# A change to a kernel

A Trainium2 kernel in raw Bass. Each change is traced through the code before it is run; then its result is given, and at the end why.

## The inputs

From the reference program:

~~~python
kernel_name = 'mk_audio_tower_d1_tok_audfeat1024_r4_69e794'
~~~

The reference program's inputs, by name, type and shape:

~~~text
x: float32 [32, 750, 256]
L0_tok_h0: float32 [8]
L0_attn_Wk: float32 [256, 256]
L0_attn_Wr: float32 [256, 256]
L0_attn_Wo: float32 [256, 256]
L0_attn_time_decay: float32 [256]
L0_attn_time_first: float32 [256]
L0_ffn_router_w: float32 [256, 8]
L0_ffn_router_b: float32 [8]
L0_ffn_W1: float32 [8, 256, 1024]
L0_ffn_b1: float32 [8, 1024]
L0_ffn_W2: float32 [8, 1024, 256]
L0_ffn_b2: float32 [8, 256]
~~~

## The kernel

This version passes the check below. Parts that the changes do not touch are left out, as marked.

~~~python
from contextlib import ExitStack
import concourse.bass as bass
from concourse import mybir
ALU = mybir.AluOpType
ACT = mybir.ActivationFunctionType
F32 = mybir.dt.float32
F32R = mybir.dt.float32r
BF16 = mybir.dt.bfloat16
I32 = mybir.dt.int32
U32 = mybir.dt.uint32
AX = mybir.AxisListType
P = 128
B, T_IN, C = 32, 750, 256
# ... lines 14 to 19 left out
HC = C // P
SEQ = 2 * HC
TP = T + 1
REST = T - P
# ... lines 24 to 32 left out
PAIR_TOK = 2 * T
E, FF = 8, 1024
# ... lines 35 to 44 left out
ROW = C + 3
# ... lines 46 to 50 left out
WROW = 2 * FF + FC * C + FC
PIECE = (2 * FF + FC * C) // FC
W2AT, B1AT = 2 * FF, 2 * FF + FC * C
# ... lines 54 to 61 left out
SETUP = BAND1 + BAND2 + (K_FIRST * P + K_REST * REST) + R * C + LIST // P // FILL * LW + 3 * C
# ... lines 63 to 65 left out
class Pair:
    def __init__(self, q):
        self.q, self.s = q, q % 2
    def at(self, per_pair, more=0):
        return self.q * per_pair + more
    def slot_at(self, per_use, more=0):
        return self.q // 2 * per_use + more
# ... lines 73 to 77 left out
class Tables:
    def __init__(self, nc, ctx):
# ... lines 80 to 86 left out
        self.ident = sb("ident", [P, P])
        self.h = sb("h", [P, 3 * PAIRS, C])
# ... lines 89 to 92 left out
        with nc.sbuf_tensor("frames", [P, 4 * NKI * C], F32) as self.frames, nc.sbuf_tensor("setup", [P, SETUP], F32) as self.setup:
# ... lines 94 to 96 left out
        assert B1AT + 2 * HC * TS == 4 * NKI * C and B1AT <= SETUP
# ... lines 98 to 104 left out
        def sem(name):
            return ctx.enter_context(nc.semaphore(name))
        self.idx_ready = sem("idx_ready")
        self.listed = [sem("listed0"), sem("listed1")]
        self.rows_stored = [sem(f"rows_stored{s}") for s in range(XS)]
        self.placing, self.choice = sem("placing"), sem("choice")
        self.xt_done, self.xhi_done, self.xlo_done = sem("xt_done"), sem("xhi_done"), sem("xlo_done")
        self.whi_done, self.wlo_done = sem("whi_done"), sem("wlo_done")
        self.w_in, self.tid_in, self.x_in = ([sem(f"{n}{s}") for s in range(2)] for n in ("w_in", "tid_in", "x_in"))
# ... lines 114 to 137 left out
def rounds(body, drain):
    def pairs(i):
        return [Pair(i - lag) if 0 <= i - lag < PAIRS else None for lag in range(STEPS)]
# ... lines 141 to 144 left out
def tokens_to_experts(nc, x, taps, taps_down, wkT, wrT, woT, decay, first, rw, rb, ew, out, rows, lists, tables):
# ... lines 146 to 150 left out
    def sem(name):
        return ctx.enter_context(nc.semaphore(name))
    with ctx:
        wk, wr, wo = sb("wk", [P, HC, C]), sb("wr", [P, HC, C]), sb("wo", [P, HC, C])
# ... lines 155 to 160 left out
        for n in (BAND1, BAND2, K_FIRST * P, K_REST * REST, R * C, LIST // P // FILL * LW, 3 * C):
# ... lines 162 to 164 left out
        nobody, xn = nobody.bitcast(U32), xn.rearrange("p (t c) -> p t c", c=C)
        ident = tables.ident
        before, ones = sb("before", [P, P], BF16), sb("ones", [P, P], BF16)
# ... lines 168 to 174 left out
        st1, st2 = sb("st1", [P, 3, 6]), sb("st2", [P, 3, 6])
        mv1, mv2 = sb("mv1", [P, 3, 2]), sb("mv2", [P, 3, 2])
        lv1, rs1, nb1 = (sb(n, [P, 3]) for n in ("lv1", "rs1", "nb1"))
        lv2, rs2, nb2 = (sb(n, [P, 3]) for n in ("lv2", "rs2", "nb2"))
# ... lines 179 to 191 left out
        oT = sb("oT", [P, HC, PAIR_TOK])
        h1 = sb("h1", [P, 2, 3, C])
# ... lines 194 to 196 left out
            sb(n, [P, 3, E]) for n in ("lg", "eq", "cand", "oh1", "lg2", "cand2", "oh2", "place", "pl1", "pl2"))
        sel = sb("sel", [P, 3, E], BF16)
        m1, m2, i1, i2, dm, ed, ed1 = (sb(n, [P, 3]) for n in ("m1", "m2", "i1", "i2", "dm", "ed", "ed1"))
        slots = tables.slots
        reach_i, nth_i = sb("reach_i", [P, E, DEEP], I32), sb("nth_i", [P, AHEAD], I32)
        whole, behind = sb("whole", [P, E, DEEP]), sb("behind", [P, AHEAD, E, DEEP])
        at, group = sb("at", [P, AHEAD]), sb("group", [P, AHEAD])
        reg = sb("reg", [P, E])
        ej, part, found = tables.ej, tables.part, tables.found
        conv_ps, wo_ps, kr_ps = ps("conv_ps", 2), ps("wo_ps", 2), [ps("kr_ps0"), ps("kr_ps1")]
        tp_ps, cnt_ps = ps("tp_ps"), ps("cnt_ps")
        x2_ps = tp_ps[:, 0:3 * P], wo_ps[:, 512:512 + 3 * P]
        lg_ps = cnt_ps[:, 0:24].rearrange("p (t e) -> p t e", e=E)
        rank_ps, tot_ps = cnt_ps[:, 32:56], cnt_ps[:, 64:72]
        params, loaded = sem("params"), sem("loaded")
        iotas, consts, bands, filt_done, ready = sem("iotas"), sem("consts"), sem("bands"), sem("filt_done"), sem("ready")
        setup_act, pads = sem("setup_act"), sem("pads")
        seeded = sem("seeded")
        x_loaded = [sem("x_loaded0"), sem("x_loaded1")]
        h1_stored = [sem("h1_stored0"), sem("h1_stored1")]
# ... lines 217 to 223 stand in the diff
        diffs, clamped, exps, state = sem("diffs"), sem("clamped"), sem("exps"), sem("state")
        inv_ready, o_ready, wo_done = sem("inv_ready"), sem("o_ready"), sem("wo_done")
        xn2_ready, t2T_done, t2T_taken = sem("xn2_ready"), sem("t2T_done"), sem("t2T_taken")
        lg_done, gate_exp, rank_done = sem("lg_done"), sem("gate_exp"), sem("rank_done")
        choice, placing = tables.choice, tables.placing
        early = sem("early")
        xt_done, xhi_done, xlo_done = tables.xt_done, tables.xhi_done, tables.xlo_done
# ... lines 231 to 237 stand in the diff
        @block.sync
        def _(sp):
            for dst, src, step in ((band1, taps, 2), (band2, taps_down, 1)):
                sp.dma_start(dst[0:KM, :], bass.AP(src.tensor, src.offset, [[step, KM], [1, dst.shape[1]]])).then_inc(bands, 16)
            sp.dma_start(dec[:, :], decay).then_inc(params, 16)
            sp.dma_start(u[:, :], first).then_inc(params, 16)
            def load(q):
                if q.q >= 2:
                    sp.wait_ge(conv_done, q.at(1, -1))
                for b in range(2):
                    for lo, n in ((0, K_FIRST), (K_FIRST, K_REST)):
                        src = x[q.at(2, b), STARTS[lo]:STARTS[lo] + n * P, :].rearrange("(s p) c -> p s c", p=P)
                        sp.dma_start(xin[:, q.s, b, lo:lo + n], src).then_inc(x_loaded[q.s], 16)
            load(Pair(0))
            for dst, src in ((wk, wkT), (wr, wrT), (wo, woT), (rws, rw)):
                sp.dma_start(dst[:, :, :], src.rearrange("(k p) n -> p k n", p=P)).then_inc(loaded, 16)
            sp.dma_start(rbs[:, :], rb.rearrange("(a k) -> a k", a=1).partition_broadcast(P)).then_inc(loaded, 16)
            load(Pair(1))
            sp.wait_ge(pads, 2)
            for f in range(FILL):
                sp.dma_start(lists.rearrange("(f p n) a -> f p (n a)", p=P, f=FILL)[f], nobody[:, :]).then_inc(zeroed, 16)
            sp.dma_start(rows[NTOK:NTOK + 1, :], zrow[0:1, 0:ROW]).then_inc(zeroed, 16)
            sp.dma_start(out[NTOK:NTOK + TS, :].rearrange("(p r) c -> p (r c)", p=P),
                         zrow[:, :]).then_inc(zeroed, 16)
# ... lines 262 to 268 stand in the diff
                sp.wait_ge(placing, q.at(N_PLACE, 7))
                put(q, rows, xs[:, q.q % XS], rows_stored[q.q % XS])
            def body(p0, p1, p2, p3, p4):
                if p0.q + 2 < PAIRS:
                    load(Pair(p0.q + 2))
                if p2:
                    put_h1(p2)
                if p4:
                    put_rows(p4)
            def drain(p1, p2, p3, p4):
                if p4:
                    put_rows(p4)
                if p2:
                    put_h1(p2)
            rounds(body, drain)
            sp.wait_ge(zeroed, 16 * (FILL + 2))
            for s in range(2):
                sp.wait_ge(h1_stored[s], 16 * (PAIRS // 2))
        @block.gpsimd
        def _(pool):
            pool.iota(diag[:, :], [[1, P]], base=0, channel_multiplier=-1).then_inc(iotas, 1)
            pool.iota(eid_i[:, :], [[1, E]], base=0, channel_multiplier=0).then_inc(iotas, 1)
            pool.iota(reg_i[:, :], [[REG, E]], base=0, channel_multiplier=0).then_inc(iotas, 1)
            pool.iota(tok_i[:, :, :], [[PAIR_TOK, PAIRS], [P, 3]], base=0, channel_multiplier=1).then_inc(iotas, 1)
            pool.iota(tables.jcol_i[:, 0:NB], [[1, NB]], base=-AHEAD, channel_multiplier=0).then_inc(iotas, 1)
            pool.iota(tables.jcol_i[:, NB:NC], [[1, NC - NB]], base=0, channel_multiplier=0).then_inc(iotas, 1)
            pool.iota(tables.lim_i[:, :], [[TS, MAXT]], base=TS, channel_multiplier=0).then_inc(iotas, 1)
            pool.iota(tables.part_i[:, 0:R], [[1, R]], base=0, channel_multiplier=R).then_inc(iotas, 1)
            pool.iota(tables.part_i[:, R:R + 1], [[0, 1]], base=0, channel_multiplier=1).then_inc(iotas, 1)
            pool.iota(reach_i[:, :, :], [[REG, E], [TS, DEEP]], base=TS, channel_multiplier=0).then_inc(iotas, 1)
            pool.iota(nth_i[:, :], [[1, AHEAD]], base=0, channel_multiplier=0).then_inc(iotas, 1)
            pool.memset(zrow[:, :], 0.0).then_inc(pads, 1)
            pool.memset(nobody[:, :], NTOK).then_inc(pads, 1)
            pool.memset(c_eps[:, :], EPS).then_inc(pads, 1)
            pool.memset(es[:, 0, :, 0:1], 0.0).then_inc(pads, 1)
            pool.memset(es[:, 1, :, 0:1], 1.0).then_inc(pads, 1)
            pool.memset(c_one[:, :, :], 1.0).then_inc(pads, 1)
            pool.memset(c_before[:, :, :], BEFORE).then_inc(pads, 1)
            pool.wait_ge(pads, 7)
            def seeds(q):
                pool.wait_ge(kr_taken, q.at(4, 2))
                pool.tensor_tensor(kpad[:, q.s, :, 0:1], kpad[:, q.s, :, 1:2], c_before[:, :, :], ALU.add).then_inc(seeded, 1)
                pool.wait_ge(kr_taken, q.at(4, 4))
# ... lines 312 to 318 stand in the diff
                    pool.wait_ge(listed[s], 96 * len(range(s, KNOWN, 2)))
                fetch.tokens(t0)
                fetch.tokens(t1)
                h_read(2 * R * ROW + WROW)
                fetch.weights(t0)
            def first_rows(j, blocks):
                for s in range(XS):
                    pool.wait_ge(rows_stored[s], 16 * len(range(s, KNOWN, XS)))
                pool.wait_ge(tables.tid_in[j.s], 16)
                h_read(2 * R * ROW)
                fetch.rows(j, blocks, KNOWN * PAIR_TOK)
            def second_weights():
                h_read(2 * (R * ROW + WROW))
                fetch.weights(t1)
            def body(p0, p1, p2, p3, p4):
                if p1:
                    seeds(p1)
                if p4 and p4.q == KNOWN:
                    first_lists()
                if p4 and p4.q == KNOWN + 1:
                    first_rows(t0, range(0, 3))
                if p4 and p4.q == KNOWN + 2:
                    first_rows(t0, range(3, R))
                    first_rows(t1, range(0, 2))
                if p4 and p4.q == KNOWN + 3:
                    first_rows(t1, range(2, R))
                if p4:
                    fetch.scatter(p4)
            def drain(p1, p2, p3, p4):
                if p1:
                    seeds(p1)
                    second_weights()
                if p4.q < PAIRS - 1:
                    fetch.scatter(p4)
            pool.wait_ge(zeroed, 16 * (FILL + 2))
            pool.wait_ge(consts, 7)
            rounds(body, drain)
        @block.scalar
        def _(act):
            act.preload_act_table_set("natural_log_exp_and_others")
            act.wait_ge(params, 32)
            act.activation(nw[:, :], dec[:, :], ACT.Exp).then_inc(setup_act, 1)
            act.wait_ge(consts, 8)
            def hidden_in(q):
# ... lines 363 to 368 stand in the diff
                act.wait_ge(kr_done, q.at(4, j + 1))
                act.activation(dst, kr_ps[k][:, 0:PAIR_TOK].rearrange("p (b t) -> p b t", b=2), ACT.Copy).then_inc(kr_taken, 1)
            def root(q, stats, n, at, var, lv, rs, done):
                act.wait_ge(stats, q.at(n, at))
                act.activation(lv[:, :], var, ACT.Ln, bias=c_eps[:, 0:1]).then_inc(done, 1)
                act.wait_ge(done, q.at(2, 1))
                act.activation(rs[:, :], lv[:, :], ACT.Exp, scale=-0.5).then_inc(done, 1)
# ... lines 376 to 382 stand in the diff
                for t in range(3):
                    act.activation(xn[:, t, :], tile_of_h(q, t), ACT.Identity,
# ... lines 385 to 390 stand in the diff
                                   bias=nb2[:, t:t + 1], scale=rs2[:, t:t + 1]).then_inc(xn2_ready, 1)
            def xnT_in(q):
                act.wait_ge(kr_done, q.at(4))
                for k in range(HC):
                    act.wait_ge(t1_done, q.at(HC, k + 1))
                    act.activation(xnT[:, k, :], kr_ps[k][:, 0:PAIR_TOK], ACT.Copy).then_inc(t1_taken, 1)
            def x2T_in(q):
                act.wait_ge(lg_done, q.at(1))
                for k in range(HC):
                    act.wait_ge(t2T_done, q.at(HC, k + 1))
                    act.activation(x2T[:, k, :], x2_ps[k], ACT.Copy).then_inc(t2T_taken, 1)
            def gate(q):
                act.wait_ge(choice, q.at(N_CHOICE, 10))
                act.wait_ge(placing, q.at(N_PLACE))
                act.activation(ed[:, :], dm[:, :], ACT.Exp).then_inc(gate_exp, 1)
            def sigmoid_exp(q):
                act.wait_ge(kr_taken, q.at(4, 4))
                act.wait_ge(state, q.at(N_STATE))
                act.activation(er[:, :, :], v[:, q.s, :, 1:TP], ACT.Exp, scale=-1.0).then_inc(er_ready, 1)
            def decays(q):
                act.wait_ge(diffs, q.at(N_DIFF, 2))
# ... lines 412 to 416 left out
                act.wait_ge(state, q.at(N_STATE))
# ... lines 418 to 422 left out
            def log_sigmoid(q):
                act.wait_ge(state, q.at(N_STATE, 1))
                act.activation(lner[:, :, :], er[:, :, :], ACT.Ln).then_inc(inv_ready, 1)
            def log_divisor(q):
                act.wait_ge(state, q.at(N_STATE, 3))
                act.activation(lnd[:, :, :], den[:, :, :], ACT.Ln).then_inc(inv_ready, 1)
            def inverse(q):
                act.wait_ge(state, q.at(N_STATE, 5))
                act.wait_ge(o_ready, q.at(1))
                act.activation(inv[:, :, :], lsum[:, :, :], ACT.Exp, scale=-1.0).then_inc(inv_ready, 1)
            def first_weights(pieces):
                act.wait_ge(tables.w_in[0], 16)
                act.wait_ge(conv_done, PAIRS)
                for k in pieces:
                    act.activation(tables.whi0[:, k * PIECE:(k + 1) * PIECE], tables.raw[:, 0, k * PIECE:(k + 1) * PIECE], ACT.Copy).then_inc(whi_done, 1)
            def first_rows():
                for k in range(HC):
                    act.wait_ge(xt_done, k + 1)
                    act.activation(tables.xhi0[:, k, :], xt[k], ACT.Copy).then_inc(xhi_done, 1)
            def body(p0, p1, p2, p3, p4):
                hidden_in(p0)
                if p4:
                    gate(p4)
                if p1:
                    kr(p1, 0)
                if p3:
                    norm_2(p3)
                if p1:
                    kr(p1, 1)
                if p2:
                    inverse(p2)
                if p3:
                    x2T_in(p3)
                root_1(p0)
                if p1:
                    kr(p1, 2)
                    kr(p1, 3)
                norm_1(p0)
                if p1:
                    sigmoid_exp(p1)
                    decays(p1)
# ... lines 464 to 469 stand in the diff
                    root_2(p2)
            def drain(p1, p2, p3, p4):
                if p4:
                    gate(p4)
                if p1:
                    kr(p1, 0)
                if p3:
                    norm_2(p3)
                if p1:
                    kr(p1, 1)
                if p2:
                    inverse(p2)
                if p3:
                    x2T_in(p3)
                if p1:
                    kr(p1, 2)
                    kr(p1, 3)
                    sigmoid_exp(p1)
                    decays(p1)
# ... lines 489 to 494 stand in the diff
                    first_rows()
                if p2:
                    root_2(p2)
            rounds(body, drain)
        @block.tensor
        def _(pe):
            pe.wait_ge(bands, 32)
            mats = []
            for s, start in enumerate(STARTS):
                o, n = (0, P) if s < K_FIRST else (P, REST)
                dst = conv_ps[:, s * P:(s + 1) * P] if s < K_FIRST else conv_ps[:, 512 + (s - K_FIRST) * REST:512 + (s - K_FIRST + 1) * REST]
                for q in range(NKM):
                    a = P + start - 2 * KM * q + LEFT
                    if 0 < a < BAND1 - P:
                        b = 2 * KM + 2 * o - KM * q
                        mats.append((dst, band1[0:KM, a:a + P], band2[0:KM, b:b + 2 * n:2], s))
            for i, (dst, lhs, rhs, s) in enumerate(mats):
                last = pe.matmul(dst, lhs, rhs, start=i == 0 or mats[i - 1][3] != s, stop=i == len(mats) - 1 or mats[i + 1][3] != s)
            last.then_inc(filt_done, 1)
            pe.wait_ge(ready, 2)
            pe.wait_ge(consts, 4)
            def transposes(src, dst, done, k):
                for t in range(3):
                    last = pe.transpose(dst[:, t * P:(t + 1) * P], src[:, t, k * P:(k + 1) * P], ident[:, :])
                last.then_inc(done, 1)
            def parts(b):
                low, high = ([(filt[:, s, o:o + REST], s) for s in HALVES[o // REST]] for o in (0, REST))
                return low, high, [(filt_rest[:, s, :], K_FIRST + s) for s in range(K_REST)]
            def conv(q):
                pe.wait_ge(x_loaded[q.s], q.slot_at(64, 64))
                pe.wait_ge(h_taken, q.at(1))
                thirds = [(b, part) for b in range(2) for part in parts(b)]
                for t in range(3):
                    for n in range(HALF_N):
                        for half, (b, part) in enumerate(thirds[2 * t:2 * t + 2]):
                            if n < len(part):
                                weights, block = part[n]
                                last = pe.matmul(conv_ps[half * REST:(half + 1) * REST, t * C:(t + 1) * C], weights, xin[:, q.s, b, block, :],
                                                 start=n == 0, stop=n == len(part) - 1)
# ... lines 534 to 545 stand in the diff
                pe.wait_ge(kr_taken, q.at(4, max(0, j - 1)))
                m = j % 2
                for k in range(HC):
                    last = pe.matmul(kr_ps[m][:, 0:PAIR_TOK], (wk, wr)[j // 2][:, k, m * P:(m + 1) * P], xnT[:, k, :],
                                     start=k == 0, stop=k == HC - 1)
                last.then_inc(kr_done, 1)
            def ranks(q):
                pe.wait_ge(placing, q.at(N_PLACE))
                pe.wait_ge(choice, q.at(N_CHOICE, N_CHOICE))
                flat = sel[:, :, :].rearrange("p t e -> p (t e)")
                pe.matmul(rank_ps[:, 2 * E:3 * E], ones[:, :], flat[:, 0:E], start=True, stop=False, skip_group_check=True)
                pe.matmul(rank_ps[:, E:3 * E], ones[:, :], flat[:, 0:2 * E], start=False, stop=False, skip_group_check=True)
                pe.matmul(rank_ps, before[:, :], flat, start=False, stop=True, skip_group_check=True)
                for t in range(3):
                    last = pe.matmul(tot_ps, ones[:, :], sel[:, t, :], start=t == 0, stop=t == 2)
                last.then_inc(rank_done, 1)
            def transpose_1(q):
                pe.wait_ge(xn_ready, q.at(3, 3))
                pe.wait_ge(kr_taken, q.at(4))
                for k in range(HC):
                    transposes(xn, kr_ps[k], t1_done, k)
            def transpose_2(q):
                pe.wait_ge(xn2_ready, q.at(3, 3))
                pe.wait_ge(t2T_taken, q.at(HC))
                for k in range(HC):
                    transposes(xs[:, q.q % XS], x2_ps[k], t2T_done, k)
            def first_rows():
                pe.wait_ge(h_taken, PAIRS)
                pe.wait_ge(tables.x_in[0], 16 * R)
                for k in range(HC):
                    for r in range(R):
                        last = pe.transpose(xt[k][:, r * P:(r + 1) * P], tables.xg[:, 0, r, k * P:(k + 1) * P], ident[:, :])
                    last.then_inc(xt_done, 1)
            def logits(q):
                pe.wait_ge(t2T_taken, q.at(HC, HC))
                if q.q:
                    pe.wait_ge(placing, q.at(N_PLACE, 2 - N_PLACE))
                for t in range(3):
                    for k in range(HC):
                        last = pe.matmul(cnt_ps[:, t * E:(t + 1) * E], x2T[:, k, t * P:(t + 1) * P], rws[:, k, :],
                                         start=k == 0, stop=k == HC - 1)
                last.then_inc(lg_done, 1)
            def body(p0, p1, p2, p3, p4):
                conv(p0)
                if p1:
                    if p1.q == 0:
                        pe.wait_ge(loaded, 16 * 5)
                    kr(p1, 0)
                if p4:
                    ranks(p4)
                if p1:
                    kr(p1, 1)
                    kr(p1, 2)
                if p3:
                    transpose_2(p3)
                if p1:
                    kr(p1, 3)
# ... lines 603 to 608 stand in the diff
                if p1:
                    kr(p1, 0)
                if p4:
                    ranks(p4)
                if p1:
                    kr(p1, 1)
                    kr(p1, 2)
                if p3:
                    transpose_2(p3)
                if p1:
                    kr(p1, 3)
# ... lines 620 to 625 stand in the diff
            rounds(body, drain)
        @block.vector
        def _(dve):
            dve.wait_ge(iotas, 4)
            dve.tensor_scalar(ident[:, :], diag[:, :], 0.0, None, ALU.is_equal).then_inc(consts, 1)
            dve.tensor_scalar(before[:, :], diag[:, :], 0.0, None, ALU.is_gt).then_inc(consts, 1)
            dve.memset(ones[:, :], 1.0).then_inc(consts, 1)
            dve.memset(wseq[:, :, :], 0.0).then_inc(consts, 1)
            dve.tensor_copy(eid[:, :], eid_i[:, :]).then_inc(consts, 1)
            dve.tensor_copy(ends[:, :], reg_i[:, :]).then_inc(consts, 1)
            dve.tensor_copy(tid[:, :, :, :], tok_i[:, :, :].unsqueeze(3).to_broadcast([P, PAIRS, 3, LW])).then_inc(consts, 1)
            dve.wait_ge(params, 32)
            dve.wait_ge(setup_act, 1)
            dve.tensor_scalar(w[:, :], nw[:, :], -1.0, None, ALU.mult).then_inc(consts, 1)
            dve.wait_ge(filt_done, 1)
            dve.tensor_copy(filt[:, :, :], conv_ps[:, 0:K_FIRST * P].rearrange("p (s t) -> p s t", t=P)).then_inc(ready, 1)
            rest = conv_ps[:, 512:512 + K_REST * REST].rearrange("p (s t) -> p s t", t=REST)
            dve.tensor_copy(filt_rest[:, :, :], rest).then_inc(ready, 1)
            dve.wait_ge(consts, 8)
            for k in range(HC):
                dve.tensor_scalar(wseq[:, 2 * k:2 * k + 2, :], wseq[:, 2 * k:2 * k + 2, :], w[:, k:k + 1], None, ALU.add).then_inc(consts, 1)
# ... lines 647 to 654 left out
            dve.wait_ge(consts, 16)
            dve.wait_ge(pads, 7)
            dve.wait_ge(loaded, 16 * 5)
            def flat(a):
                return a.rearrange("p a t -> p (a t)")
            def over_e(a):
                return a.unsqueeze(2).to_broadcast([P, 3, E])
            def over_t(a):
                return a.unsqueeze(1).to_broadcast([P, 3, E])
            def chosen(q, k):
                dve.wait_ge(choice, q.at(N_CHOICE, k))
            def placed(q, k):
                dve.wait_ge(placing, q.at(N_PLACE, k))
            def statistic_1(q, t):
                if t == 0:
                    dve.wait_ge(h_taken, q.at(1, 1))
                    dve.wait_ge(ln1, q.at(N_LN1))
                dve.bn_stats(st1[:, t, :], tile_of_h(q, t)).then_inc(ln1, 1)
            def mean_1(q, t):
                dve.wait_ge(ln1, q.at(N_LN1, t + 1))
# ... lines 675 to 684 stand in the diff
                dve.wait_ge(used, q.at(3))
                dve.scalar_tensor_tensor(out=nb[:, :], in0=mv[:, :, 0], scalar=-1.0, in1=rs[:, :], op0=ALU.mult, op1=ALU.mult).then_inc(done, 1)
            def shift_1(q):
                shift(q, mv1, rs1, nb1, rstd1, xn_ready, ln1)
            def shift_2(q):
                shift(q, mv2, rs2, nb2, rstd2, xn2_ready, ln2)
            def running_max(q):
                dve.wait_ge(kr_taken, q.at(4, 2))
                dve.wait_ge(seeded, q.at(2, 1))
                dve.wait_ge(diffs, q.at(N_DIFF))
                dve.tensor_tensor_scan(flat(pp[:, :, :]), flat(wseq[:, :, :]), flat(kpad[:, q.s]), NEG, ALU.add, ALU.max).then_inc(diffs, 1)
            def difference(q):
                dve.wait_ge(clamped, q.at(4))
                dve.wait_ge(exps, q.at(N_EXP))
                dve.wait_ge(diffs, q.at(N_DIFF, 1))
                dve.tensor_tensor(dl[:, :, :], kpad[:, q.s, :, 1:TP], pp[:, :, 0:T], ALU.subtract).then_inc(diffs, 1)
            def sigmoid_divisor(q):
                dve.wait_ge(er_ready, q.at(1, 1))
                dve.tensor_scalar(flat(er[:, :, :]), flat(er[:, :, :]), EMAX, 1.0, ALU.min, ALU.add).then_inc(state, 1)
            def weights_sum(q):
                dve.wait_ge(exps, q.at(N_EXP, 1))
                dve.tensor_tensor_scan(flat(sb_[:, :, :]), flat(e1s), flat(e2s), 0.0, ALU.mult, ALU.add).then_inc(state, 1)
            def divisor(q):
                dve.wait_ge(inv_ready, q.at(N_INV))
                dve.wait_ge(exps, q.at(N_EXP, N_EXP))
                dve.wait_ge(state, q.at(N_STATE, 2))
                dve.scalar_tensor_tensor(out=den[:, :, :], in0=ey[:, :, :], scalar=CAP, in1=sb_[:, :, 0:T],
                                         op0=ALU.min, op1=ALU.add).then_inc(state, 1)
            def value_now(q):
                dve.wait_ge(kr_taken, q.at(4, 4))
                dve.wait_ge(exps, q.at(N_EXP, N_EXP))
                dve.wait_ge(state, q.at(N_STATE))
                dve.scalar_tensor_tensor(out=t2[:, :, :], in0=ey[:, :, :], scalar=CAP, in1=v[:, q.s, :, 1:TP],
                                         op0=ALU.min, op1=ALU.mult).then_inc(state, 1)
            def log_sum(q):
                dve.wait_ge(inv_ready, q.at(N_INV, 2))
                dve.tensor_tensor(flat(lsum[:, :, :]), flat(lnd[:, :, :]), flat(lner[:, :, :]), ALU.add).then_inc(state, 1)
            def weighted(q):
                dve.wait_ge(exps, q.at(N_EXP, 1))
                dve.wait_ge(seeded, q.at(2, 2))
                dve.wait_ge(state, q.at(N_STATE))
                dve.tensor_tensor(flat(e2sv[:, :, :]), flat(e2s), flat(v[:, q.s]), ALU.mult).then_inc(state, 1)
            def weighted_sum(q):
                dve.wait_ge(state, q.at(N_STATE, 6))
                dve.tensor_tensor_scan(flat(sa[:, :, :]), flat(e1s), flat(e2sv[:, :, :]), 0.0, ALU.mult, ALU.add).then_inc(state, 1)
            def numerator(q):
                dve.wait_ge(state, q.at(N_STATE, 7))
                dve.wait_ge(o_ready, q.at(1))
                dve.tensor_tensor(num[:, :, :], t2[:, :, :], sa[:, :, 0:T], ALU.add).then_inc(state, 1)
            def output(q):
                dve.wait_ge(state, q.at(N_STATE, N_STATE))
# ... lines 736 to 746 stand in the diff
                dve.tensor_tensor(lg[:, :, :], lg_ps, over_t(rbs[:, :]), ALU.add).then_inc(choice, 1)
            def best(q):
                chosen(q, 1)
                dve.tensor_reduce(m1[:, :], lg[:, :, :], AX.X, ALU.max).then_inc(choice, 1)
            def is_best(q):
                chosen(q, 2)
                dve.tensor_tensor(eq[:, :, :], lg[:, :, :], over_e(m1[:, :]), ALU.is_equal).then_inc(choice, 1)
            def best_numbers(q):
                chosen(q, 3)
                dve.scalar_tensor_tensor(out=cand[:, :, :], in0=eq[:, :, :], scalar=-float(E), in1=over_t(eid[:, :]),
                                         op0=ALU.mult, op1=ALU.add).then_inc(choice, 1)
            def first_number(q):
                chosen(q, 4)
                dve.tensor_reduce(i1[:, :], cand[:, :, :], AX.X, ALU.min).then_inc(choice, 1)
            def is_first(q):
                chosen(q, 5)
                if q.q:
                    placed(q, 5 - N_PLACE)
                dve.tensor_tensor(oh1[:, :, :], cand[:, :, :], over_e(i1[:, :]), ALU.is_equal).then_inc(choice, 1)
            def other_logits(q):
# ... lines 767 to 777 left out
            def first_expert(q):
                dve.wait_ge(rows_stored[q.q % XS], q.q // XS * 16)
                dve.tensor_scalar(xs[:, q.q % XS, :, C + 2], i1[:, :], float(E), None, ALU.add).then_inc(choice, 1)
# ... lines 781 to 802 left out
            def whole_tiles():
                placed(Pair(KNOWN - 1), 2)
# ... lines 805 to 862 left out
            def first_gate(q):
                placed(q, 4)
                dve.reciprocal(xs[:, q.q % XS, :, C], ed1[:, :]).then_inc(placing, 1)
            def second_gate(q):
                placed(q, 6)
                dve.tensor_tensor(xs[:, q.q % XS, :, C + 1], ed[:, :], xs[:, q.q % XS, :, C], ALU.mult).then_inc(placing, 1)
# ... lines 869 to 876 left out
            def body(p0, p1, p2, p3, p4):
# ... lines 878 to 910 left out
                if p1:
                    running_max(p1)
                if p4 and p4.q == KNOWN - 1:
                    first_list_rows()
                    first_numbers()
                if p4:
                    second_places(p4)
                if p3:
                    lg_in(p3)
                if p1:
                    difference(p1)
                if p3:
                    best(p3)
                if p4:
                    gate_sum(p4)
                    first_places(p4)
                if p3:
                    is_best(p3)
                if p4:
                    first_gate(p4)
                if p1:
# ... lines 932 to 939 stand in the diff
                    first_number(p3)
                if p2:
                    statistic_2(p2, 0)
                if p3:
                    is_first(p3)
                if p2:
                    statistic_2(p2, 1)
                if p3:
                    other_logits(p3)
                if p2:
                    statistic_2(p2, 2)
                if p4:
                    first_slots(p4)
                if p3:
                    second(p3)
                if p4:
                    second_slots(p4)
                if p2:
                    mean_2(p2, 0)
                if p3:
# ... lines 960 to 982 left out
            def drain(p1, p2, p3, p4):
# ... lines 984 to 1015 left out
                    region()
                    first_weights(range(2, 3))
                if p3 and not p2:
                    first_weights(range(6, FC))
                    first_rows()
                if p3:
                    lg_in(p3)
                    best(p3)
                    is_best(p3)
                    best_numbers(p3)
                    first_number(p3)
                    is_first(p3)
                    other_logits(p3)
                    second(p3)
                    is_second_best(p3)
                    margin(p3)
                    first_expert(p3)
                    second_numbers(p3)
                    second_number(p3)
                    is_second(p3)
                    selected(p3)
# ... lines 1037 to 1043 stand in the diff
                        mean_2(p2, t)
                if p1:
                    weights_sum(p1)
                    divisor(p1)
                    value_now(p1)
                    log_sum(p1)
            rounds(body, drain)
class Tile:
    def __init__(self, n):
        self.n, self.s, self.i = n, n % 2, (n + 1) % 4
        self.r = SIZES[n] if self.exists() else R
        self.col = {R: 0, RH: NB}[self.r] + SIZES[:max(n, 0)].count(self.r)
    def number(self):
        return self.n
    def first(self):
        return self.n == 0
    def last(self):
        return self.n == NT - 1
    def nxt(self):
        return Tile(self.n + 1)
    def prev(self):
# ... lines 1065 to 1079 left out
    def at(self, per, more=0):
        return self.n * per + more
# ... lines 1082 to 1090 left out
def experts(nc, ew, b2, out, rows, lists, tables):
# ... lines 1092 to 1096 left out
    def sem(name):
        return ctx.enter_context(nc.semaphore(name))
    with ctx:
# ... lines 1100 to 1102 left out
        b1, b2s = sb("b1", [P, 2, FC]), sb("b2s", [P, 2, C])
# ... lines 1104 to 1107 left out
        ysum, yout = sb("ysum", [P, 2, R, C]), sb("yout", [P, 2, R, C])
# ... lines 1109 to 1113 left out
        idx_ready, w_in, tid_in, x_in, waits_over = tables.idx_ready, tables.w_in, tables.tid_in, tables.x_in, sem("waits_over")
        b2_in, y_sent = ([sem(f"{n}{s}") for s in range(2)] for n in ("b2_in", "y_sent"))
        xt_done, xhi_done, xlo_done = tables.xt_done, tables.xhi_done, tables.xlo_done
        whi_done, wlo_done, b1_done = tables.whi_done, tables.wlo_done, sem("b1_done")
        tab = sem("tab")
        hp_done, hid_done, hhi_done, hlo_done = sem("hp_done"), sem("hid_done"), sem("hhi_done"), sem("hlo_done")
        acc_done, y_taken, y_ready, marks = sem("acc_done"), sem("y_taken"), sem("y_ready"), sem("marks")
        N_MARK = 6
        ident, ends, region, onesE = tables.ident, tables.ends, tables.region, tables.ones[:, 0:E]
# ... lines 1123 to 1136 left out
        def acc_of(j, r):
            bank, half = (r, 0) if j.last() else (r // 2, r % 2)
            return acc[j.s][bank][:, half * C:(half + 1) * C]
        block = ctx.enter_context(nc.Block(no_gpsimd_drain=True))
        @block.gpsimd
        def _(pool):
# ... lines 1143 to 1151 left out
            def first():
                fetch.scatter(Pair(PAIRS - 1))
# ... lines 1154 to 1206 left out
        def _(act):
            def x_high(j, k):
                act.wait_ge(xt_done, j.at(HC, k + 1))
                act.activation(xhi[j.s][:, k, 0:j.r * P], xt[k][:, 0:j.r * P], ACT.Copy).then_inc(xhi_done, 1)
            def w_high(j, k):
# ... lines 1212 to 1214 left out
                act.activation(whi[j.s][:, a], raw[:, j.s, a], ACT.Copy).then_inc(whi_done, 1)
            def gated(j):
                act.wait_ge(marks, j.at(N_MARK, N_MARK))
                act.wait_ge(y_sent[j.s], j.rows_in_slot())
                for r in range(j.r):
                    act.wait_ge(y_taken, j.rows(r + 1))
                    act.activation(yout[:, j.s, r, :], ysum[:, j.s, r, :], ACT.Copy, scale=gate[:, j.i, r:r + 1]).then_inc(y_ready, 1)
# ... lines 1222 to 1248 left out
        def _(pe):
            def transposes(j):
                pe.wait_ge(x_in[j.s], j.rows_in_slot(j.r))
                pe.wait_ge(xlo_done, j.at(HC))
                for k in range(HC):
                    for r in range(j.r):
                        last = pe.transpose(xt[k][:, r * P:(r + 1) * P], xg[:, j.s, r, k * P:(k + 1) * P], ident[:, :])
                    last.then_inc(xt_done, 1)
            def up(j, c):
# ... lines 1258 to 1263 left out
                for k in range(HC):
                    at = k * FF + c * P
                    for w_, x_ in ((whi, xhi), (wlo, xhi), (whi, xlo)):
                        last = pe.matmul(hp[c % 2][:, 0:j.r * P], w_[j.s][:, at:at + P], x_[j.s][:, k, 0:j.r * P], start=n == 0, stop=n == 3 * HC - 1)
                        n += 1
                last.then_inc(hp_done, 1)
            def down(j, c):
                pe.wait_ge(hlo_done, j.at(FC, c + 1))
                pe.wait_ge(wlo_done, j.at(FC, 5 + c * C // PIECE))
                if c == 0 and j.prev().exists() and j.prev().prev().exists():
                    pe.wait_ge(y_taken, j.prev().rows())
                at = W2AT + c * C
                for r in range(j.r):
                    for n, (h_, w_) in enumerate(((hhi, whi), (hhi, wlo), (hlo, whi))):
                        last = pe.matmul(acc_of(j, r), h_[:, c % 4, r * P:(r + 1) * P], w_[j.s][:, at:at + C],
                                         start=c == 0 and n == 0 and (r % 2 == 0 or j.last()), stop=c == FC - 1 and n == 2 and (r % 2 == 1 or r == j.r - 1), skip_group_check=True)
                if c == FC - 1:
                    last.then_inc(acc_done, 1)
# ... lines 1282 to 1290 left out
            def down_last():
                pe.wait_ge(hlo_done, LAST.at(FC, FC))
                pe.wait_ge(wlo_done, LAST.at(FC, FC))
                for r in range(LAST.r):
                    for c in (FC - 2, FC - 1):
                        at = W2AT + c * C
                        for n, (h_, w_) in enumerate(((hhi, whi), (hhi, wlo), (hlo, whi))):
                            last = pe.matmul(acc_of(LAST, r), h_[:, c % 4, r * P:(r + 1) * P], w_[LAST.s][:, at:at + C],
                                             start=False, stop=c == FC - 1 and n == 2, skip_group_check=True)
                    last.then_inc(acc_done, 1)
# ... lines 1301 to 1303 left out
        def _(dve):
# ... lines 1305 to 1313 left out
            def mark(j):
# ... lines 1315 to 1323 left out
                dve.scalar_tensor_tensor(out=gA[:, m], in0=xg[:, j.s, m, C + 2], scalar=e_j, in1=xg[:, j.s, m, C],
                                         op0=ALU.is_equal, op1=ALU.mult).then_inc(marks, 1)
                dve.scalar_tensor_tensor(out=gB[:, m], in0=xg[:, j.s, m, C + 2], scalar=e_j, in1=xg[:, j.s, m, C + 1],
# ... lines 1327 to 1551 left out
def kernel(x, L0_tok_h0, L0_attn_Wk, L0_attn_Wr, L0_attn_Wo, L0_attn_time_decay, L0_attn_time_first,
# ... lines 1553 to 1559 left out
    w2 = arr(L0_ffn_W2).reshape(E, FC, P, C).transpose(0, 2, 1, 3).reshape(E, P, FC * C)
# ... lines 1561 to 1575 left out
    out = nc.dram_tensor("out_rows", (NTOK + TS, C), F32, kind="ExternalOutput").ap()
    audio_tower(nc, **args, out=out)
    r = run_bass_kernel_spmd(nc, [arrays], core_ids=[0])
    return r.results[0]["out_rows"][0:NTOK].reshape(B, T, C)
~~~

## The check

Each version is built for the chip and then run in the instruction-level simulator with its race detector on. The run must end, and the outputs must be finite and agree with the reference within bounds. A version can fail by a data race, a semaphore race, a deadlock, NaN or inf, wrong values, a read of memory that it has not written, or a refusal by the build. The simulator fills memory that was never written with NaN and refuses most reads of bytes that still belong to an earlier tile.

## Change 1, to the kernel above

~~~diff
--- before.py
+++ after.py
@@ -217,7 +217,7 @@
         rows_stored, listed = tables.rows_stored, tables.listed
         zeroed = sem("zeroed")
         conv_done, h_taken = sem("conv_done"), sem("h_taken")
-        ln1, ln2 = sem("ln1"), sem("ln2")
+        ln1, ln2, h1_in = sem("ln1"), sem("ln2"), sem("h1_in")
         rstd1, rstd2 = sem("rstd1"), sem("rstd2")
         xn_ready, t1_done, t1_taken = sem("xn_ready"), sem("t1_done"), sem("t1_taken")
         kr_done, kr_taken, er_ready = sem("kr_done"), sem("kr_taken"), sem("er_ready")
@@ -231,7 +231,7 @@
         whi_done, wlo_done = tables.whi_done, tables.wlo_done
         t0 = Tile(0)
         xt = [conv_ps[:, 512 * k:512 * k + TS] for k in range(HC)]
-        N_LN1, N_LN2, N_DIFF, N_EXP, N_STATE, N_INV, N_CHOICE = 7, 8, 2, 3, 8, 3, 15
+        N_LN1, N_LN2, N_DIFF, N_EXP, N_STATE, N_INV, N_CHOICE = 7, 7, 2, 3, 8, 3, 15
         def tile_of_h(q, t):
             return h[:, q.at(3, t), :]
         block = ctx.enter_context(nc.Block(no_gpsimd_drain=True))
@@ -262,7 +262,7 @@
             def put(q, dst, src, done):
                 sp.dma_start(dst[q.at(PAIR_TOK):q.at(PAIR_TOK, PAIR_TOK), :].rearrange("(t p) c -> p t c", p=P), src).then_inc(done, 16)
             def put_h1(q):
-                sp.wait_ge(ln2, q.at(N_LN2, 1))
+                sp.wait_ge(h1_in, q.at(1, 1))
                 put(q, out, h1[:, q.s], h1_stored[q.s])
             def put_rows(q):
                 sp.wait_ge(choice, q.at(N_CHOICE, 11))
@@ -312,7 +312,7 @@
                 pool.tensor_tensor(v[:, q.s, :, 0:1], v[:, q.s, :, 1:2], c_one[:, :, :], ALU.mult).then_inc(seeded, 1)
             fetch, t1 = Fetch(pool, tables, ew, rows, lists), t0.nxt()
             def h_read(words):
-                pool.wait_ge(ln2, Pair((words - 1) // (3 * C)).at(N_LN2, 1))
+                pool.wait_ge(wo_done, Pair((words - 1) // (3 * C)).at(1, 1))
             def first_lists():
                 pool.wait_ge(tables.idx_ready, AHEAD)
                 for s in range(2):
@@ -363,6 +363,10 @@
                 act.wait_ge(conv_done, q.at(1, 1))
                 act.activation(h[:, q.at(3):q.at(3, 3), :], conv_ps[:, 0:3 * C].rearrange("p (t c) -> p t c", c=C),
                                ACT.Copy).then_inc(h_taken, 1)
+            def h1_from(q):
+                act.wait_ge(ln2, q.at(N_LN2, 3))
+                act.wait_ge(h1_stored[q.s], q.slot_at(16))
+                act.activation(h1[:, q.s], wo_ps[:, 0:3 * C].rearrange("p (t c) -> p t c", c=C), ACT.Copy).then_inc(h1_in, 1)
             def kr(q, j):
                 k = j % 2
                 dst = (kpad[:, q.s, 2 * k:2 * k + 2, 1:TP], v[:, q.s, 2 * k:2 * k + 2, 1:TP])[j // 2]
@@ -376,7 +380,7 @@
             def root_1(q):
                 root(q, ln1, N_LN1, 6, mv1[:, :, 1], lv1, rs1, rstd1)
             def root_2(q):
-                root(q, ln2, N_LN2, 7, mv2[:, :, 1], lv2, rs2, rstd2)
+                root(q, ln2, N_LN2, 6, mv2[:, :, 1], lv2, rs2, rstd2)
             def norm_1(q):
                 act.wait_ge(ln1, q.at(N_LN1, N_LN1))
                 act.wait_ge(t1_done, q.at(HC))
@@ -385,6 +389,7 @@
                                    bias=nb1[:, t:t + 1], scale=rs1[:, t:t + 1]).then_inc(xn_ready, 1)
             def norm_2(q):
                 act.wait_ge(ln2, q.at(N_LN2, N_LN2))
+                act.wait_ge(h1_in, q.at(1, 1))
                 act.wait_ge(rows_stored[q.q % XS], q.q // XS * 16)
                 for t in range(3):
                     act.activation(xs[:, q.q % XS, t, 0:C], h1[:, q.s, t, :], ACT.Identity,
@@ -464,6 +469,8 @@
                     now(p1)
                     log_sigmoid(p1)
                 xnT_in(p0)
+                if p2:
+                    h1_from(p2)
                 if p1:
                     log_divisor(p1)
                 if p2:
@@ -489,6 +496,9 @@
                     now(p1)
                     log_sigmoid(p1)
                     first_weights(range(0, 3))
+                if p2:
+                    h1_from(p2)
+                if p1:
                     log_divisor(p1)
                 if p2 and not p1:
                     first_weights(range(3, FC))
@@ -534,12 +544,17 @@
                 last.then_inc(conv_done, 1)
             def project(q):
                 pe.wait_ge(o_ready, q.at(1, 1))
-                pe.wait_ge(ln2, q.at(N_LN2))
-                pe.wait_ge(t2T_taken, q.at(HC))
                 for t in range(3):
                     for k in range(HC):
-                        last = pe.matmul(wo_ps[:, t * C:(t + 1) * C], oT[:, k, t * P:(t + 1) * P], wo[:, k, :], start=k == 0, stop=k == HC - 1)
+                        last = pe.matmul(wo_ps[:, t * C:(t + 1) * C], oT[:, k, t * P:(t + 1) * P], wo[:, k, :], start=False, stop=k == HC - 1,
+                                         skip_group_check=True)
                 last.then_inc(wo_done, 1)
+            def carry(q):
+                pe.wait_ge(h1_in, q.at(1))
+                pe.wait_ge(t2T_taken, q.at(HC))
+                pe.wait_ge(h_taken, q.at(1, 1))
+                for t in range(3):
+                    pe.matmul(wo_ps[:, t * C:(t + 1) * C], ident[:, :], tile_of_h(q, t), start=t != 1, stop=False, skip_group_check=True)
             def kr(q, j):
                 if j == 0:
                     pe.wait_ge(t1_taken, q.at(HC, HC))
@@ -603,6 +618,7 @@
                 if p3:
                     logits(p3)
                 if p2:
+                    carry(p2)
                     project(p2)
                 transpose_1(p0)
             def drain(p1, p2, p3, p4):
@@ -620,6 +636,7 @@
                 if p3:
                     logits(p3)
                 if p2:
+                    carry(p2)
                     project(p2)
                 if p1:
                     first_rows()
@@ -675,10 +692,11 @@
                 dve.bn_aggr(mv1[:, t, :], st1[:, t, :]).then_inc(ln1, 1)
             def statistic_2(q, t):
                 if t == 0:
-                    dve.wait_ge(ln2, q.at(N_LN2, 1))
-                dve.bn_stats(st2[:, t, :], h1[:, q.s, t, :]).then_inc(ln2, 1)
+                    dve.wait_ge(wo_done, q.at(1, 1))
+                    dve.wait_ge(ln2, q.at(N_LN2))
+                dve.bn_stats(st2[:, t, :], wo_ps[:, t * C:(t + 1) * C]).then_inc(ln2, 1)
             def mean_2(q, t):
-                dve.wait_ge(ln2, q.at(N_LN2, t + 2))
+                dve.wait_ge(ln2, q.at(N_LN2, t + 1))
                 dve.bn_aggr(mv2[:, t, :], st2[:, t, :]).then_inc(ln2, 1)
             def shift(q, mv, rs, nb, roots, used, done):
                 dve.wait_ge(roots, q.at(2, 2))
@@ -736,11 +754,6 @@
                 dve.wait_ge(inv_ready, q.at(N_INV, N_INV))
                 dve.wait_ge(wo_done, q.at(1))
                 dve.tensor_tensor(flat(oT[:, :, :]), flat(num[:, :, :]), flat(inv[:, :, :]), ALU.mult).then_inc(o_ready, 1)
-            def residual(q):
-                dve.wait_ge(wo_done, q.at(1, 1))
-                dve.wait_ge(h1_stored[q.s], q.slot_at(16))
-                dve.tensor_tensor(h1[:, q.s], wo_ps[:, 0:3 * C].rearrange("p (t c) -> p t c", c=C),
-                                  h[:, q.at(3):q.at(3, 3), :], ALU.add).then_inc(ln2, 1)
             def lg_in(q):
                 dve.wait_ge(lg_done, q.at(1, 1))
                 chosen(q, 0)
@@ -932,8 +945,6 @@
                     sigmoid_divisor(p1)
                 if p3:
                     best_numbers(p3)
-                if p2:
-                    residual(p2)
                 if p4:
                     second_gate(p4)
                 if p3:
@@ -1037,7 +1048,6 @@
                 if p2 and not p1:
                     first_weights(range(3, 6))
                 if p2:
-                    residual(p2)
                     for t in range(3):
                         statistic_2(p2, t)
                     for t in range(3):
~~~

### Trace

**Step 1. Hunks in order.**
- Semaphores: `h1_in` is new.
- `N_LN2` goes from 8 to 7.
- `put_h1` waits on `h1_in` at q+1 in place of `ln2`.
- `h_read` waits on `wo_done` in place of `ln2`.
- ACT gains `h1_from`, which reads `wo_ps[:, 0:768]`, writes `h1[:, q.s]` and increments `h1_in`.
- `root_2` waits for 6, and `norm_2` also waits on `h1_in`.
- ACT body calls `h1_from(p2)` after `xnT_in`.
- ACT drain calls it before `log_divisor`, ahead of `first_weights(range(3, FC))`.
- PE `project` loses two waits and uses `start=False`. New `carry` multiplies `ident` by `tile_of_h` into `wo_ps`, and is called before `project` in body and drain.
- DVE `statistic_2` reads `wo_ps`, and `mean_2` waits for t+1.
- DVE `residual` is removed from definition, body and drain.

**Step 2. Flags in PSUM.** `wo_ps` has two banks. t=0 is columns 0-255 and t=1 is 256-511, both in bank 0; t=2 is 512-767 in bank 1. `start=t != 1` gives start, none, start. The Trainium skill's PSUM page says a first matmul clears the bits of the whole bank on its quadrants, and that a later one without the flag overwrites where the bit is clear. So t=0 clears bank 0 and sets its own columns, t=1 finds clear bits and overwrites, and t=2 clears bank 1, old transpose bits included. `project` then adds with `start=False` on set bits. The sum is h plus the projection.

**Step 3. Operands.** `ident` is [128,128] and `tile_of_h` is [128,256], both in SBUF, with PSUM output inside one bank per matmul. `bn_stats` reads one fp32 PSUM input of 256 columns. The ACT copy reads PSUM and writes SBUF. Nothing here breaks an operand rule.

**Step 4. Counts on `ln2`.** Each pair gives three `bn_stats`, three `bn_aggr` and one shift, so 7. For q=0 the ACT copy waits for 3, the root for 6, the norm for 7. For q=7 these are 52, 55 and 56; for q=15, 108, 111 and 112. `statistic_2(q, 0)` waits for 7q, which covers `mean_2(q-1)` reading `st2`. The counts agree.

**Step 5. Can `carry(q)` overwrite `wo_ps` while it is read?** `pe.wait_ge(h1_in, q.at(1))` needs the copy of q-1. That copy waited for `ln2` at 7(q-1)+3, hence for the three statistics. `t2T_taken` at 2q covers ACT's read of `x2_ps[1]` in bank 1. In the other direction, `transpose_2(q)` waits for `xn2_ready` at 3q+3, and `norm_2(q)` waits for `h1_in` at q+1. DVE and ACT reads of a bank are separated by the `ln2` wait. Both banks are guarded.

**Step 6. The slots of `h1`.** The copy waits for `h1_stored[q.s]` at 16*(q//2): 0 for q=0 and 1, 16 for q=2, 112 for q=15. The older reader `norm_2(q-2)` is covered too, since `shift_2(q-1)` waits for `xn2_ready` at 3(q-1), and the copy's `ln2` wait lies beyond that shift. The store and the norm both wait for `h1_in` at q+1.

**Step 7. `h` reused by the fetches.** `carry(q)` and `project(q)` are on the same engine, and `wo_done` is on the last matmul of `project`. The Trainium skill's TensorE page says matmuls start and complete in program order. Thus `wo_done` at q+1 means that `carry` has read `h`. `norm_1(q)` and `statistic_1(q)` lie before it through `xn_ready` and `o_ready`.

**Step 8. Waiting in a body step, say i=7 (p0=7, p1=6, p2=5, p3=4, p4=3).** ACT reaches `h1_from(5)` after `xnT_in(7)`, and needs three statistics of pair 5. Those need `wo_done` at 6, from `carry(5)` and `project(5)`. `carry(5)` needs `h1_in` at 5 (step 6) and `t2T_taken` at 10, from `x2T_in(4)`, earlier on ACT. The printed DVE lines between `difference(p1)` and `statistic_2(p2, 2)` hold no `log_sum`, so DVE does not need the later `log_divisor(6)`. Lines 878 to 910 are left out, but `log_sum(6)` depends on `difference(6)`, issued after them. No cycle appears there.

**Step 9. First drain step, i=16 (p1=15, p2=14).** ACT issues `first_weights(range(0, 3))`, then `h1_from(14)`, then `log_divisor(15)`. DVE issues `statistic_2(14, t)`. If DVE needs `whi_done` at 3, ACT has produced pieces 0 to 2 before it blocks. `log_divisor(15)` needs `divisor(15)`, issued after the statistics, which need nothing from it. This step finishes.

**Step 10. Second drain step, i=17 (p1=None, p2=15).** Do the queues still line up? On ACT the printed order is

`if p2: h1_from(p2)`
`if p1: log_divisor(p1)`
`if p2 and not p1: first_weights(range(3, FC))`

so `h1_from(15)` comes first and waits for `ln2` at 15*7+3 = 108. Only after it come the activations that write `whi0` pieces 3 to 7 and bring `whi_done` from 3 to 8. On DVE the printed order is

`if p2 and not p1: first_weights(range(3, 6))`
`if p2: for t in range(3): statistic_2(p2, t)`

so the statistics that carry `ln2` from 105 to 108 stand behind DVE's pieces 3, 4 and 5.

**Step 11. What does DVE's `first_weights` wait for?** Its body is in lines left out. The printed parts show ACT as writer of all pieces of `whi0` (0-2, then 3 to FC-1), with `whi_done` counting them. The experts then use `whi` and `wlo` as high and low parts, with `wlo_done` counted by piece. DVE's ranges end at 3, 6 and FC, following ACT's. A low part is raw minus the high part, so DVE's piece 3 must read `whi0` piece 3 and needs `whi_done` at 4. The exact wait is unseen; the data dependence is strong.

Then DVE waits for `whi_done` at 4, which ACT raises only after `h1_from(15)`. ACT waits for `ln2` at 108, which DVE raises only after its piece 5. Previously ACT met no `ln2` wait for pair 15 until `root_2`, after the weights, so the cycle is new.

**Step 12. Rest of the queues.** SP waits in `put_h1(15)` for `h1_in` at 16, which never comes. PE completes `carry(15)` and `project(15)`, so it offers no way out.

**Step 13. Weighing.** Flags, counts, slots and h reuse hold. The crossed order of `h1_from` and `first_weights(range(3, FC))` in the second drain step is met on every schedule, since both queues are in order. The forecast is a deadlock between ACT and DVE, resting on the one inferred `whi_done` dependence.

Verdict before the run: it deadlocks (chance of passing: 7 in 100).

### Result

The version deadlocked.

~~~text
DeadlockException: Deadlock detected!
simulate(): machine quiescent with 8 timeline(s) still parked — deadlock:
  Core 0: ACT waits for DVE, DVE waits for ACT.
  Core 0: ACT is stuck at I-1698 (EventSemaphore, just before kernel.py:369): ln2 (Sem137) is 105 and must be >= 108. DVE I-4748 (BNStats, kernel.py:697) would add 1, but comes 4 instructions after I-4741, where DVE is stuck; 6 more instructions would add to it.
  Core 0: DVE is stuck at I-4741 (TensorTensor, kernel.py:862): whi_done (Sem111) is 3 and must be >= 4. ACT I-1702 (Activation, kernel.py:442) would add 1, but comes 3 instructions after I-1698, where ACT is stuck; 244 more instructions would add to it.
  Core 0: PE is stuck at I-2917 (EventSemaphore, just before kernel.py:528): xn2_ready (Sem154) is 45 and must be >= 48. ACT I-1721 (Activation, kernel.py:395) would add 1, but comes 15 instructions after I-1698, where ACT is stuck; 2 more instructions would add to it.
  Core 0: PL is stuck at I-653 (RegisterMove, just before kernel.py:122): placing (Sem106) is 126 and must be >= 135. DVE I-4759 (TensorTensor, kernel.py:812) would add 1, but comes 11 instructions after I-4741, where DVE is stuck; 17 more instructions would add to it.
  Core 0: SP is stuck at I-227 (DMACopy, kernel.py:263): h1_in (Sem138) is 15 and must be >= 16. ACT I-1699 (Activation, kernel.py:369) would add 1, but comes 1 instruction after I-1698, where ACT is stuck.
~~~

## Trying a fix

Steps 10 and 11 found it. ACT's `ln2` 105 against 108 is `h1_from(15)`; DVE's `whi_done` 3 against 4 is piece 3 in `first_weights(range(3, 6))`. The repair puts ACT's remaining pieces before the copy; moving it beside `root_2(p2)` does that, and `first_rows()` also keeps its old place.

~~~diff
--- before.py
+++ after.py
@@ -497,6 +497,4 @@
                     log_sigmoid(p1)
                     first_weights(range(0, 3))
-                if p2:
-                    h1_from(p2)
                 if p1:
                     log_divisor(p1)
@@ -505,4 +503,5 @@
                     first_rows()
                 if p2:
+                    h1_from(p2)
                     root_2(p2)
             rounds(body, drain)
~~~

ACT raises `whi_done` to 8 before it waits for `ln2` at 108, so DVE reaches its statistics. PE stood at `transpose_2(15)`, past its `first_rows()`, so ACT's `first_rows()` has its `xt_done`. In the first drain step `log_divisor(15)` now precedes the copy of pair 14, but `divisor(15)` needs no `h1_in`. Counts stay the same. The remaining risk is a race or wrong value in the last steps that the deadlock hid, which seems small. Chance of passing: 88 in 100.

The patched version passed the check.

The pass shows that both queues drain, and the check found no race or wrong value in the steps that the deadlock had hidden; the patched version was not run on a chip. It cures the fault. It also places the copy of pair 14 behind `log_divisor(15)`, which the fault did not call for. "`divisor(15)` needs no `h1_in`" holds only directly: it stands behind `statistic_2(14, t)`, whose `wo_done` rests on `carry(14)` and `h1_in` at 14. The copy of pair 13, in the last body step, supplies that count, so no cycle arises.

## Why change 1 failed

The rule is that an instruction behind an unmet wait on an in-order queue cannot supply what that wait needs. The Trainium skill's PSUM page gives the ScalarE and VectorE queues as strict FIFO, so a chip would hang too (not run). Before the change, ACT's first wait on `ln2` for the last pair was in `root_2(p2)`, after the weights, and DVE wrote `h1` itself, by the addition in `residual`.

The trace in hindsight. Steps 10 and 11 decided it, and the run bears them out.

Step 11 has one slip: DVE's ranges ending at "3, 6 and FC, following ACT's". ACT's printed ranges end at 3 and FC only, none at 6. The cycle does not depend on it.

Step 11 inferred DVE's `whi_done` wait from left-out lines, and the message confirms it. Step 8 rested partly on left-out DVE lines; the counts reached by pair 15 settle that the earlier steps ran. Step 12 is confirmed, with PE already past `project(15)`. The patched version's pass bears out the flags and the operands of steps 2 and 3.

To carry over. When work moves from one in-order engine to another and brings a new wait, compare the queues of all engines on the path of that wait in every prologue, body and drain step, including side work such as the weight pieces. What the wait needs must not stand behind a wait for something that the waiting engine issues later.
